# A change to a kernel

A Trainium2 kernel in Tile for eight cores. Each change is traced through the code before it is run; then its result is given, and at the end why.

## The reference

~~~python
import numpy as np
import jax
import jax.numpy as jnp
def _softmax(x, axis=-1):
    return jax.nn.softmax(x, axis=axis)
def _gelu(x):
    return jax.nn.gelu(x, approximate=True)
def _silu(x):
    return jax.nn.silu(x)
def _sigmoid(x):
    return jax.nn.sigmoid(x)
def _layernorm(x, axis=-1, eps=1e-05):
    m = jnp.mean(x, axis=axis, keepdims=True)
    v = jnp.var(x, axis=axis, keepdims=True)
    return (x - m) / jnp.sqrt(v + eps)
def _scatter_add(tgt, idx, src, axis=0):
    return tgt.at[idx].add(src)
def _segment_sum(src, seg, n):
    return jax.ops.segment_sum(src, seg, n)
kernel_name = 'mk_flamingo_gated_d1_seqx_r8_7691e2'
def setup_float32(seed: int=0):
    np.random.seed(seed)
    _w = jnp.asarray
    def _rec_inputs():
        import jax
        import jax.numpy as jnp
        _rk = jax.random.key(0)
        x = -0.0002928 + 1 * jax.random.normal(jax.random.fold_in(_rk, 1), (8, 56, 128), jnp.float32)
        _lenS = 56 - jax.random.randint(jax.random.fold_in(_rk, 7), (8,), 0, max(1, 56 // 4) + 1, jnp.int32)
        _lenS2 = 1500 - jax.random.randint(jax.random.fold_in(_rk, 8), (8,), 0, max(1, 1500 // 4) + 1, jnp.int32)
        _ctx_1024P = jax.random.normal(jax.random.fold_in(_rk, 11), (8, 16, 128), jnp.float32)
        _ctx_1024c = jax.random.dirichlet(jax.random.fold_in(_rk, 511), 0.3 * jnp.ones((16,), jnp.float32), (8, 1500))
        _ctx_1024t = jnp.einsum('bsk,bkd->bsd', _ctx_1024c, _ctx_1024P)
        _ctx_1024t = _ctx_1024t * jax.lax.rsqrt(jnp.mean(jnp.square(_ctx_1024t)) + 1e-12) * 0.953939
        ctx_1024 = 2.81802e-05 + 1.00001 * (_ctx_1024t + 0.3 * jax.random.normal(jax.random.fold_in(_rk, 611), (8, 1500, 128), jnp.float32))
        _g = jax.random.normal(jax.random.fold_in(_rk, 9001), (2, 1), jnp.float32)
        _g = jnp.sign(_g) * jnp.maximum(jnp.abs(_g), 1.0) + (_g == 0) * 1.0
        g_xattn = _g[0]
        g_ffn = _g[1]
        return (x, ctx_1024, g_xattn, g_ffn)
    x, ctx_1024, g_xattn, g_ffn = _rec_inputs()
    def _L0_xattn_setup():
        import jax, jax.numpy as jnp
        import numpy as np
        D_MODEL = 128
        N_HEADS = 16
        HEAD_DIM = D_MODEL // N_HEADS
        key = jax.random.key(0)
        k1, k2, k3, k4, k5, k6 = jax.random.split(key, 6)
        B, T_q, T_kv = (4, 128, 512)
        s = 1.0 / np.sqrt(D_MODEL)
        return {'query': jax.random.normal(k1, (B, T_q, D_MODEL), dtype=jnp.float32), 'kv_source': jax.random.normal(k2, (B, T_kv, D_MODEL), dtype=jnp.float32), 'w_q': jax.random.normal(k3, (D_MODEL, D_MODEL), dtype=jnp.float32) * s, 'w_k': jax.random.normal(k4, (D_MODEL, D_MODEL), dtype=jnp.float32) * s, 'w_v': jax.random.normal(k5, (D_MODEL, D_MODEL), dtype=jnp.float32) * s, 'w_o': jax.random.normal(k6, (D_MODEL, D_MODEL), dtype=jnp.float32) * s}
    _L0_xattn_all = _L0_xattn_setup()
    _L0_xattn_in = {k: v for k, v in _L0_xattn_all.items() if k in ('w_q', 'w_k', 'w_v', 'w_o')}
    del _L0_xattn_all
    def _L0_ffn_setup():
        import jax, jax.numpy as jnp
        import numpy as np
        H = 128
        F = 512
        E = 8
        TOP_K = 2
        B, S = (1, 256)
        key = jax.random.key(0)
        k0, k1, k2, k3 = jax.random.split(key, 4)
        hidden_states = jax.random.normal(k0, (B, S, H), dtype=jnp.float32)
        gate_w = jax.random.normal(k1, (E, H), dtype=jnp.float32) * 0.02
        gate_up_w = jax.random.normal(k2, (E, 2 * F, H), dtype=jnp.float32) * 0.02
        down_w = jax.random.normal(k3, (E, H, F), dtype=jnp.float32) * 0.02
        return {'hidden_states': hidden_states, 'gate_w': gate_w, 'gate_up_w': gate_up_w, 'down_w': down_w}
    _L0_ffn_all = _L0_ffn_setup()
    _L0_ffn_in = {k: v for k, v in _L0_ffn_all.items() if k in ('gate_w', 'gate_up_w', 'down_w')}
    del _L0_ffn_all
    return {'x': x, 'ctx_1024': ctx_1024, 'g_xattn': g_xattn, 'g_ffn': g_ffn, 'L0_xattn_w_q': _L0_xattn_in['w_q'], 'L0_xattn_w_k': _L0_xattn_in['w_k'], 'L0_xattn_w_v': _L0_xattn_in['w_v'], 'L0_xattn_w_o': _L0_xattn_in['w_o'], 'L0_ffn_gate_w': _L0_ffn_in['gate_w'], 'L0_ffn_gate_up_w': _L0_ffn_in['gate_up_w'], 'L0_ffn_down_w': _L0_ffn_in['down_w']}
def reference_float32(x, ctx_1024, g_xattn, g_ffn, L0_xattn_w_q, L0_xattn_w_k, L0_xattn_w_v, L0_xattn_w_o, L0_ffn_gate_w, L0_ffn_gate_up_w, L0_ffn_down_w):
    import jax
    import jax.numpy as jnp
    def _L0_xattn_ref(query, kv_source, w_q, w_k, w_v, w_o):
        import jax, jax.numpy as jnp
        import numpy as np
        D_MODEL = 128
        N_HEADS = 16
        HEAD_DIM = D_MODEL // N_HEADS
        B, T_q, _ = query.shape
        T_kv = kv_source.shape[1]
        q = (query @ w_q.T).reshape(B, T_q, N_HEADS, HEAD_DIM)
        k = (kv_source @ w_k.T).reshape(B, T_kv, N_HEADS, HEAD_DIM)
        v = (kv_source @ w_v.T).reshape(B, T_kv, N_HEADS, HEAD_DIM)
        scale = HEAD_DIM ** (-0.5)
        attn = jax.nn.softmax(jnp.einsum('bqhd,bkhd->bhqk', q, k) * scale, axis=-1)
        out = jnp.einsum('bhqk,bkhd->bqhd', attn, v).reshape(B, T_q, D_MODEL)
        return out @ w_o.T
    def _L0_ffn_ref(hidden_states, gate_w, gate_up_w, down_w):
        import jax, jax.numpy as jnp
        import numpy as np
        H = 128
        F = 512
        E = 8
        TOP_K = 2
        B, S = (1, 256)
        b, s, h = hidden_states.shape
        x = hidden_states.reshape(-1, h)
        router_logits = x @ gate_w.T
        probs = jax.nn.softmax(router_logits.astype(jnp.float32), axis=-1)
        topw, sel = jax.lax.top_k(probs, TOP_K)
        topw = topw / jnp.sum(topw, axis=-1, keepdims=True)
        topw = topw.astype(x.dtype)
        combine = jnp.sum(jax.nn.one_hot(sel, E, dtype=x.dtype) * topw[..., None], axis=1)
        gu = jnp.einsum('th,efh->etf', x, gate_up_w)
        gate, up = (gu[..., :F], gu[..., F:])
        hact = up * jax.nn.gelu(gate, approximate=False)
        expert_out = jnp.einsum('etf,ehf->eth', hact, down_w)
        out = jnp.einsum('eth,te->th', expert_out, combine)
        return out.reshape(b, s, h)
    x = x + jnp.tanh(g_xattn[0]) * _L0_xattn_ref(_layernorm(x, axis=-1), ctx_1024, L0_xattn_w_q, L0_xattn_w_k, L0_xattn_w_v, L0_xattn_w_o)
    x = x + jnp.tanh(g_ffn[0]) * _L0_ffn_ref(_layernorm(x, axis=-1), L0_ffn_gate_w, L0_ffn_gate_up_w, L0_ffn_down_w)
    return x
_drawn_inputs = setup_float32
def setup_float32(seed=0):
    import zlib
    import numpy as np
    out = dict(_drawn_inputs(seed))
    spreads = {}
    factors = {'L0_ffn_gate_w': 8.0, 'L0_ffn_gate_up_w': 7.562, 'L0_ffn_down_w': 7.538}
    for name, (base, spread) in spreads.items():
        noise = np.random.default_rng([zlib.crc32(name.encode()), seed]).standard_normal(out[name].shape)
        drawn = base * np.exp(spread * noise) if base else spread * noise
        out[name] = jnp.asarray(drawn.astype(out[name].dtype))
    for name, factor in factors.items():
        out[name] = (out[name] * factor).astype(out[name].dtype)
    return out
def setup_inputs():
    return {k: jnp.asarray(v).astype(jnp.bfloat16) for k, v in setup_float32(0).items()}
def reference(**inputs):
    out = reference_float32(**{k: v.astype(jnp.float32) for k, v in inputs.items()})
    return jax.tree.map(lambda v: v.astype(jnp.bfloat16), out)
~~~

## The kernel

This version passes the check below.

~~~python
import math
from concourse import mybir
BF = mybir.dt.bfloat16
F32 = mybir.dt.float32
ACTF = mybir.ActivationFunctionType
ALU = mybir.AluOpType
ENG = mybir.EngineType
T, S, D, H, HD = 56, 1500, 128, 16, 8
E, F = 8, 512
TP = 64
KS = 128
KT = 12
ROWS = [min(KS, S - k * KS) for k in range(KT)]
EPS = 1e-5
BANK = 2048
def input_shard_spec():
    sh = ("core_a", "core_b", "hbm")
    return {"x": (sh, None, None), "ctx_1024": (sh, None, None)}
def kernel(tc, ins, outs):
    nc = tc.nc
    x_in, ctx_in = ins["x"], ins["ctx_1024"]
    out = outs[0]
    pe, ve, ac, gp = nc.tensor, nc.vector, nc.scalar, nc.gpsimd
    with (
        tc.sbuf_pool(name="sb", bufs=1) as sb,
        tc.psum_pool(name="ps", bufs=1) as ps,
    ):
        def bank(name, b, n=1, dt=F32):
            per = 512 if dt == F32 else 1024
            shape = [128, per] if n == 1 else [128, n, per]
            return ps.tile(shape, dt, name=name, offset=b * BANK)
        def sbt(shape, dt, name):
            return sb.tile(shape, dt, name=name)
        with tc.manual_schedule(engines={ENG.PE, ENG.Activation, ENG.DVE, ENG.Pool, ENG.SP}):
            ac.preload_act_table_set("natural_log_exp_and_others")
            x_t = sbt([T, D], BF, "x_t")
            nc.sync.dma_start(out=x_t[:], in_=x_in[0])
            ctxT = sbt([128, 1536], BF, "ctxT")
            nc.sync.dma_start_transpose(out=ctxT[:, 0:512], in_=ctx_in[0, 0:512, :])
            nc.sync.dma_start_transpose(out=ctxT[:, 512:1488], in_=ctx_in[0, 512:1488, :])
            ctxT2 = sbt([128, 16], BF, "ctxT2")
            nc.sync.dma_start_transpose(out=ctxT2[:, :], in_=ctx_in[0, 1484:1500, :])
            wq_t = sbt([128, 128], BF, "wq_t")
            ac.dma_start(out=wq_t[:], in_=ins["L0_xattn_w_q"][:, :])
            wk_t = sbt([128, 128], BF, "wk_t")
            ac.dma_start(out=wk_t[:], in_=ins["L0_xattn_w_k"][:, :])
            onesb = sbt([128, 128], BF, "onesb")
            gp.memset(onesb[:], 1.0)
            idb = sbt([128, 128], BF, "idb")
            gp.affine_select(out=idb[:], in_=onesb[:], pattern=[[-1, 128]], compare_op=ALU.is_equal, fill=0.0, base=0, channel_multiplier=1)
            wv_t = sbt([128, 128], BF, "wv_t")
            gp.dma_start(out=wv_t[:], in_=ins["L0_xattn_w_v"][:, :])
            m16 = sbt([128, H, T], BF, "m16")
            m16a = sbt([128, H, T], BF, "m16a")
            ve.memset(m16a[:], 1.0)
            wrm = sbt([128, 512], BF, "wrm")
            ve.memset(wrm[:], 0.5)
            gp.affine_select(out=m16[:], in_=m16a[:], pattern=[[-8, H], [0, T]], compare_op=ALU.is_ge, fill=0.0, base=0, channel_multiplier=1)
            gp.affine_select(out=m16[:], in_=m16[:], pattern=[[8, H], [0, T]], compare_op=ALU.is_ge, fill=0.0, base=7, channel_multiplier=-1)
            g_t = sbt([128, 2], BF, "g_t")
            gp.dma_start(out=g_t[:, 0:1], in_=ins["g_xattn"][:].partition_broadcast(128))
            gp.dma_start(out=g_t[:, 1:2], in_=ins["g_ffn"][:].partition_broadcast(128))
            wo_t = sbt([128, 128], BF, "wo_t")
            gp.dma_start(out=wo_t[:], in_=ins["L0_xattn_w_o"][:, :])
            gw_t = sbt([E, 128], BF, "gw_t")
            gp.dma_start(out=gw_t[:], in_=ins["L0_ffn_gate_w"][:, :])
            vv = sbt([128, KT, 8, 17], BF, "vv")
            gp.memset(vv[:, :, :, 16:17], 1.0)
            pbuf = [sbt([128, H, TP], BF, f"pbuf{i}") for i in range(3)]
            for i in range(3):
                gp.memset(pbuf[i][:, :, T:TP], 1.0)
            onesd = sbt([128, 128], F32, "onesd")
            gp.memset(onesd[:], 1.0 / D)
            idf = sbt([128, 128], F32, "idf")
            gp.tensor_copy(idf[:], idb[:])
            pm = sbt([128, 2], F32, "pm")
            gp.memset(pm[:], 1.0)
            ccb = sbt([128, E], BF, "ccb")
            gp.memset(ccb[:], 0.0)
            guT = sbt([128, E * 2 * F], BF, "guT")
            gu_flat = ins["L0_ffn_gate_up_w"][:, :, :].rearrange("e f h -> (e f) h")
            for i in range(4):
                nc.sync.dma_start_transpose(out=guT[:, i * 2048:(i + 1) * 2048], in_=gu_flat[i * 2048:(i + 1) * 2048, :])
            dnT = sbt([128, 4, E * 128], BF, "dnT")
            dn_flat = ins["L0_ffn_down_w"][:, :, :].rearrange("e h f -> (e h) f")
            for i in range(2):
                nc.sync.dma_start_transpose(out=dnT[:, :, i * 512:(i + 1) * 512], in_=dn_flat[i * 512:(i + 1) * 512, :])
            nwarm = [0]
            def warm(b, n, cols=512):
                for _ in range(n):
                    w = ps.tile([128, 512], F32, name=f"warm{nwarm[0]}", offset=b * BANK)
                    nwarm[0] += 1
                    pe.matmul(w[:, 0:cols], lhsT=wrm[:, 0:128], rhs=wrm[:, 0:cols], start=True, stop=True)
            def mm(o, l, r, start=True, stop=True, **kw):
                pe.matmul(o, lhsT=l, rhs=r, start=start, stop=stop, **kw)
            warm(7, 5)
            t_wq = bank("t_wq", 0, dt=BF)
            pe.transpose(t_wq[:, 0:128], wq_t[:], idb[:])
            t_wk = bank("t_wk", 1, dt=BF)
            pe.transpose(t_wk[:, 0:128], wk_t[:], idb[:])
            st = sbt([T, 6], F32, "st")
            mv = sbt([T, 2], F32, "mv")
            lnv = sbt([T, 1], F32, "lnv")
            rs = sbt([T, 1], F32, "rs")
            ve.bn_stats(out=st[:], in_=x_t[:])
            ve.bn_aggr(out=mv[:], in_=st[:])
            epsb = sbt([128, 1], F32, "epsb")
            ve.memset(epsb[:], EPS)
            ac.activation(lnv[:], mv[:, 1:2], ACTF.Ln, bias=epsb[0:T, :])
            ac.activation(rs[:], lnv[:], ACTF.Exp, scale=-0.5)
            wqT = sbt([128, 128], BF, "wqT")
            ve.tensor_copy(wqT[:], t_wq[:, 0:128])
            wkT = sbt([128, 128], BF, "wkT")
            ve.tensor_copy(wkT[:], t_wk[:, 0:128])
            xn = sbt([T, D], BF, "xn")
            ve.tensor_scalar(out=xn[:], in0=x_t[:], scalar1=mv[:, 0:1], scalar2=rs[:], op0=ALU.subtract, op1=ALU.mult)
            warm(7, 1)
            t_xn = bank("t_xn", 2, dt=BF)
            pe.transpose(t_xn[:, 0:T], xn[:], idb[0:T, 0:T])
            xnT = sbt([128, T], BF, "xnT")
            ve.tensor_copy(xnT[:], t_xn[:, 0:T])
            kT = sbt([128, 1536], BF, "kT")
            def kproj(c, b):
                n = min(512, S - c * 512)
                kp = bank(f"kp{c}", b)
                mm(kp[:, 0:n], wkT[:], ctxT[:, c * 512:c * 512 + n])
                return kp, n
            kp0, _ = kproj(0, 5)
            ac.copy(kT[:, 0:512], kp0[:, :])
            q_ps = bank("q_ps", 3)
            mm(q_ps[:, 0:T], wqT[:], xnT[:])
            qs = sbt([128, T], BF, "qs")
            ve.tensor_scalar_mul(out=qs[:], in0=q_ps[:, 0:T], scalar1=1.0 / math.sqrt(HD))
            qbd = sbt([128, H, T], BF, "qbd")
            for r in range(2):
                ve.tensor_tensor(out=qbd[:, 8 * r:8 * r + 8, :], in0=qs[:].unsqueeze(1).broadcast_to([128, 8, T]),
                                 in1=m16[:, 8 * r:8 * r + 8, :], op=ALU.mult)
            qb = qbd[:].rearrange("p a b -> p (a b)")
            def scores(k):
                s = bank(f"s{k}", 2 * (k % 3), 2)
                n = ROWS[k]
                for r in range(2):
                    mm(s[0:n, r, 0:448], kT[:, k * KS:k * KS + n], qb[:, 448 * r:448 * (r + 1)])
                return s
            def expo(k, s, halves=False):
                n = ROWS[k]
                p = pbuf[k % 3]
                if halves:
                    for r in range(2):
                        ac.activation(p[0:n, 8 * r:8 * r + 8, 0:T], s[0:n, r, 0:448].rearrange("p (a b) -> p a b", a=8), ACTF.Exp)
                else:
                    ac.activation(p[0:n].rearrange("p (r a) b -> p r a b", r=2)[:, :, :, 0:T],
                                  s[0:n, :, 0:448].rearrange("p r (a b) -> p r a b", a=8), ACTF.Exp)
            def vproj(c, b):
                vp = bank(f"vp{c}", b)
                for i in range(4):
                    k = 4 * c + i
                    mm(vp[0:ROWS[k], i * 128:(i + 1) * 128], ctxT[:, k * KS:k * KS + ROWS[k]], wvT[:])
                return vp
            def vevac(c, vp):
                def cp(r, a, b_):
                    ve.tensor_copy(vv[0:r, 4 * c + a:4 * c + b_, :, 0:16], vp[0:r, a * 128:b_ * 128].rearrange("p (k c d) -> p k c d", k=b_ - a, d=16))
                if c < 2:
                    cp(128, 0, 4)
                else:
                    cp(128, 0, 3)
                    cp(ROWS[11], 3, 4)
            acc = bank("acc", 6)
            def attnv(k):
                n = ROWS[k]
                p = pbuf[k % 3]
                for c in range(8):
                    mm(acc[:, c * 17:(c + 1) * 17], p[0:n, 2 * c:2 * c + 2, :].rearrange("p a b -> p (a b)"), vv[0:n, k, c, :],
                       start=(k == 0 and c == 0), stop=(k == KT - 1), skip_group_check=True)
            st_ = {}
            st_[0] = scores(0)
            expo(0, st_[0], True)
            t_wv = bank("t_wv", 7, dt=BF)
            pe.transpose(t_wv[:, 0:128], wv_t[:], idb[:])
            wvT = sbt([128, 128], BF, "wvT")
            ve.tensor_copy(wvT[:], t_wv[:, 0:128])
            st_[1] = scores(1)
            expo(1, st_[1])
            vp0 = vproj(0, 7)
            vevac(0, vp0)
            st_[2] = scores(2)
            expo(2, st_[2])
            attnv(0)
            ve.tensor_copy(ctxT[:, 1488:1500], ctxT2[:, 4:16])
            st_[3] = scores(3)
            expo(3, st_[3])
            kp1, _ = kproj(1, 7)
            ve.tensor_copy(kT[:, 512:1024], kp1[:, :])
            eg = sbt([128, 2], F32, "eg")
            ac.activation(eg[:], g_t[:], ACTF.Exp, scale=2.0)
            eg1 = sbt([128, 2], F32, "eg1")
            tg = sbt([128, 2], F32, "tg")
            attnv(1)
            st_[4] = scores(4)
            expo(4, st_[4])
            vp1 = vproj(1, 7)
            vevac(1, vp1)
            attnv(2)
            st_[5] = scores(5)
            expo(5, st_[5])
            kp2, n2 = kproj(2, 7)
            ve.tensor_copy(kT[:, 1024:1500], kp2[:, 0:n2])
            attnv(3)
            st_[6] = scores(6)
            expo(6, st_[6])
            vp2 = vproj(2, 7)
            vevac(2, vp2)
            attnv(4)
            st_[7] = scores(7)
            expo(7, st_[7])
            ve.tensor_scalar_add(out=eg1[:], in0=eg[:], scalar1=1.0)
            ve.reciprocal(tg[:], eg1[:])
            ve.tensor_scalar(out=tg[:], in0=tg[:], scalar1=-2.0, scalar2=1.0, op0=ALU.mult, op1=ALU.add)
            t_wo = bank("t_wo", 7, dt=BF)
            pe.transpose(t_wo[:, 0:128], wo_t[:], idb[:])
            hm = sbt([128, 2], F32, "hm")
            m16s = m16[:, :, 0:1].rearrange("p (c h) one -> p h (c one)", h=2)
            ve.reduce_sum(out=hm[:], in_=m16s, axis=mybir.AxisListType.X)
            wos = sbt([128, 1], F32, "wos")
            ve.reduce_sum(out=wos[:], in_=t_wo[:, 0:128], axis=mybir.AxisListType.X)
            ve.tensor_scalar_mul(out=wos[:], in0=wos[:], scalar1=1.0 / D)
            woN = sbt([128, 2, 128], BF, "woN")
            woC = sbt([128, 2, 128], BF, "woC")
            for hh in range(2):
                ve.tensor_scalar_mul(out=woN[:, hh, :], in0=t_wo[:, 0:128], scalar1=hm[:, hh:hh + 1])
                ve.tensor_scalar(out=woC[:, hh, :], in0=t_wo[:, 0:128], scalar1=wos[:], scalar2=hm[:, hh:hh + 1], op0=ALU.subtract, op1=ALU.mult)
            attnv(5)
            st_[8] = scores(8)
            expo(8, st_[8])
            xc = sbt([T, D], F32, "xc")
            ve.tensor_scalar_sub(out=xc[:], in0=x_t[:], scalar1=mv[:, 0:1])
            t_xc = bank("t_xc", 7)
            pe.transpose(t_xc[:, 0:T], xc[:], idf[0:T, 0:T])
            xcT = sbt([128, T], F32, "xcT")
            ve.tensor_copy(xcT[:], t_xc[:, 0:T])
            attnv(6)
            st_[9] = scores(9)
            expo(9, st_[9])
            t_gw = bank("t_gw", 7, dt=BF)
            pe.transpose(t_gw[:, 0:E], gw_t[:], idb[0:E, 0:E])
            gwT = sbt([128, E], F32, "gwT")
            ve.tensor_copy(gwT[:], t_gw[:, 0:E])
            attnv(7)
            st_[10] = scores(10)
            expo(10, st_[10])
            attnv(8)
            st_[11] = scores(11)
            expo(11, st_[11])
            attnv(9)
            attnv(10)
            warm(0, 2)
            attnv(11)
            accv = acc[:, 0:136].rearrange("p (c d) -> p c d", c=8)
            ri = sbt([128, 8], F32, "ri")
            ve.reciprocal(ri[:], accv[:, :, 16])
            on = sbt([128, 8, 16], BF, "on")
            ve.tensor_tensor(out=on[:], in0=accv[:, :, 0:16], in1=ri[:].unsqueeze(2).broadcast_to([128, 8, 16]), op=ALU.mult)
            warm(0, 2)
            t_on = bank("t_on", 1, dt=BF)
            pe.transpose(t_on[:, 0:128], on[:].rearrange("p a b -> p (a b)"), idb[:])
            onT = sbt([128, 128], BF, "onT")
            ve.tensor_copy(onT[:], t_on[:, 0:128])
            warm(0, 1)
            oc = bank("oc", 2)
            for hh in range(2):
                mm(oc[:, 0:T], woC[:, hh, :], onT[:, hh * TP:hh * TP + T], start=(hh == 0), stop=(hh == 1))
            x1c = sbt([128, T], F32, "x1c")
            ve.scalar_tensor_tensor(out=x1c[:], in0=oc[:, 0:T], scalar=tg[:, 0:1], in1=xcT[:], op0=ALU.mult, op1=ALU.add)
            sq = sbt([128, T], F32, "sq")
            ve.tensor_tensor(out=sq[:], in0=x1c[:], in1=x1c[:], op=ALU.mult)
            onat = bank("onat", 3)
            for hh in range(2):
                mm(onat[0:T, 0:128], onT[:, hh * TP:hh * TP + T], woN[:, hh, :], start=(hh == 0), stop=(hh == 1))
            vb = bank("vb", 4)
            mm(vb[:, 0:T], onesd[:], sq[:])
            lg = bank("lg", 5)
            mm(lg[0:T, 0:E], x1c[:], gwT[:])
            vt = bank("vt", 7)
            mm(vt[0:T, 0:1], sq[:], onesd[:, 0:1])
            lb = sbt([128, T], F32, "lb")
            ac.activation(lb[:], vb[:, 0:T], ACTF.Ln, bias=epsb[:])
            lt = sbt([T, 1], F32, "lt")
            ac.activation(lt[:], vt[0:T, 0:1], ACTF.Ln, bias=epsb[0:T, :])
            rb = sbt([128, T], F32, "rb")
            ac.activation(rb[:], lb[:], ACTF.Exp, scale=-0.5)
            rt = sbt([T, 1], F32, "rt")
            ac.activation(rt[:], lt[:], ACTF.Exp, scale=-0.5)
            mx = sbt([T, 8], F32, "mx")
            ve.max(out=mx[:], in_=lg[0:T, 0:E])
            dl = sbt([T, 1], F32, "dl")
            ve.tensor_tensor(out=dl[:], in0=mx[:, 1:2], in1=mx[:, 0:1], op=ALU.subtract)
            ex = sbt([T, 1], F32, "ex")
            ac.activation(ex[:], dl[:], ACTF.Exp, scale=rt[:])
            x2b = sbt([128, T], BF, "x2b")
            ve.tensor_tensor(out=x2b[:], in0=x1c[:], in1=rb[:], op=ALU.mult)
            s1 = sbt([T, E], F32, "s1")
            ve.tensor_scalar(out=s1[:], in0=lg[0:T, 0:E], scalar1=mx[:, 0:1], scalar2=None, op0=ALU.is_ge)
            p1 = sbt([T, E], F32, "p1")
            ve.scalar_tensor_tensor(out=p1[:], in0=lg[0:T, 0:E], scalar=mx[:, 1:2], in1=s1[:], op0=ALU.is_ge, op1=ALU.subtract)
            p2 = sbt([T, E], F32, "p2")
            ve.tensor_tensor(out=p2[:], in0=s1[:], in1=p1[:], op=ALU.subtract)
            den = sbt([T, 1], F32, "den")
            ve.tensor_scalar_add(out=den[:], in0=ex[:], scalar1=1.0)
            w1 = sbt([T, 1], F32, "w1")
            ve.reciprocal(w1[:], den[:])
            ve.scalar_tensor_tensor(out=ccb[0:T, :], in0=p2[:], scalar=w1[:], in1=p1[:], op0=ALU.mult, op1=ALU.add)
            x1 = sbt([T, D], F32, "x1")
            ve.scalar_tensor_tensor(out=x1[:], in0=onat[0:T, 0:128], scalar=tg[0:T, 0:1], in1=x_t[:], op0=ALU.mult, op1=ALU.add)
            warm(6, 4)
            G, U = [], []
            for i in range(4):
                G.append(bank(f"G{i}", i))
            cb = bank("cb", 7)
            def ffn_mm(dst, i, half, rhs):
                for ei in range(2):
                    e = 2 * i + ei
                    for fc in range(4):
                        col = e * 1024 + half * 512 + fc * 128
                        mm(dst[:, (ei * 4 + fc) * T:(ei * 4 + fc + 1) * T], guT[:, col:col + 128], rhs(e))
            gl = [sbt([128, 448], BF, f"gl{i}") for i in range(4)]
            for i in range(4):
                ffn_mm(G[i], i, 0, lambda e: x2b[:])
                ac.activation(gl[i][:], G[i][:, 0:448], ACTF.Gelu)
            for e in range(E):
                mm(cb[:, e * T:(e + 1) * T], ccb[:, e:e + 1].broadcast_to([128, 128]), idb[:, 0:T])
            xs = sbt([128, E, T], BF, "xs")
            for r in range(2):
                ve.tensor_tensor(out=xs[:, 4 * r:4 * r + 4, :], in0=cb[:, 224 * r:224 * r + 224].rearrange("p (a b) -> p a b", a=4),
                                 in1=x2b[:].unsqueeze(1).broadcast_to([128, 4, T]), op=ALU.mult)
            hb = [sbt([128, 8, T], BF, f"hb{i}") for i in range(4)]
            for i in range(4):
                u = bank(f"U{i}", [4, 5, 6, 7][i])
                ffn_mm(u, i, 1, lambda e: xs[:, e, :])
                ve.tensor_tensor(out=hb[i][:].rearrange("p a b -> p (a b)"), in0=u[:, 0:448], in1=gl[i][:], op=ALU.mult)
            y_ps = bank("y_ps", 0)
            for i in range(4):
                for ei in range(2):
                    e = 2 * i + ei
                    for fc in range(4):
                        mm(y_ps[0:T, 0:128], hb[i][:, ei * 4 + fc, :], dnT[:, fc, e * 128:(e + 1) * 128],
                           start=(e == 0 and fc == 0), stop=(e == E - 1 and fc == 3))
            yo = sbt([T, D], BF, "yo")
            ve.scalar_tensor_tensor(out=yo[:], in0=y_ps[0:T, 0:128], scalar=tg[0:T, 1:2], in1=x1[:], op0=ALU.mult, op1=ALU.add)
            every = sbt([T, 8, D], BF, "every")
            with tc.collective(replica_groups=[list(range(8))], shared_outs=[every[:]], sems=1) as cc_:
                (recv,) = cc_.sems
                inc = cc_.remote_dma_broadcast_einops(every[:], yo[:], remote_sem=recv, repeat="R p f -> S p R f")
                cc_.wait_inc(recv, inc, acquire=[every[:]])
            nc.sync.dma_start(out=out[:, :, :].rearrange("r p f -> p r f"), in_=every[:])
~~~

## The check

Each version is built for the chip and then run in the instruction-level simulator with its race detector on. The run must end, and the outputs must be finite and agree with the reference within bounds. A version can fail by a data race, a semaphore race, a deadlock, NaN or inf, wrong values, a read of memory that it has not written, or a refusal by the build. The simulator fills memory that was never written with NaN and refuses most reads of bytes that still belong to an earlier tile. Tile gives a tile its slot at its first write; tiles of one tag take their slots in the order in which the code first writes them, while other ready work may be reordered; a deadlock over slots is found when the kernel is built. The race detector takes semaphore waits and drains, with what follows from them, as order. Queue order serves between TensorE's matmuls and transposes, except in the row-tile case below; on another engine it does not order a compute instruction's write after an earlier compute instruction's read, whatever the distance. It also counts as data races, when nothing orders them, two engines on one PSUM bank and 32-partition quadrant, reads included; two matmuls from different row tiles of one tiling mode into one bank and quadrant; and two Pool instructions in which different Q7 cores both read or both write the same 16 partitions, the cores being counted from each operand's start partition. A wait on an engine's compute instruction covers its earlier compute instructions. Most reads of SBUF or PSUM bytes last written under another tensor's name are refused, padding included.

## Change 1, to the kernel above

~~~diff
--- before.py
+++ after.py
@@ -40,23 +40,26 @@
             nc.sync.dma_start_transpose(out=ctxT[:, 512:1488], in_=ctx_in[0, 512:1488, :])
             ctxT2 = sbt([128, 16], BF, "ctxT2")
             nc.sync.dma_start_transpose(out=ctxT2[:, :], in_=ctx_in[0, 1484:1500, :])
+            wk_t = sbt([128, 128], BF, "wk_t")
+            gp.dma_start(out=wk_t[:], in_=ins["L0_xattn_w_k"][:, :])
             wq_t = sbt([128, 128], BF, "wq_t")
             ac.dma_start(out=wq_t[:], in_=ins["L0_xattn_w_q"][:, :])
-            wk_t = sbt([128, 128], BF, "wk_t")
-            ac.dma_start(out=wk_t[:], in_=ins["L0_xattn_w_k"][:, :])
+            wv_t = sbt([128, 128], BF, "wv_t")
+            ac.dma_start(out=wv_t[:], in_=ins["L0_xattn_w_v"][:, :])
+            wrm = sbt([128, 128], BF, "wrm")
+            ve.memset(wrm[:], 0.5)
+            epsb = sbt([128, 1], F32, "epsb")
+            ve.memset(epsb[:], EPS)
             onesb = sbt([128, 128], BF, "onesb")
             gp.memset(onesb[:], 1.0)
             idb = sbt([128, 128], BF, "idb")
             gp.affine_select(out=idb[:], in_=onesb[:], pattern=[[-1, 128]], compare_op=ALU.is_equal, fill=0.0, base=0, channel_multiplier=1)
-            wv_t = sbt([128, 128], BF, "wv_t")
-            gp.dma_start(out=wv_t[:], in_=ins["L0_xattn_w_v"][:, :])
+            ms = sbt([128, H], BF, "ms")
+            gp.affine_select(out=ms[:], in_=onesb[:, 0:H], pattern=[[-8, H]], compare_op=ALU.is_ge, fill=0.0, base=0, channel_multiplier=1)
+            gp.affine_select(out=ms[:], in_=ms[:], pattern=[[8, H]], compare_op=ALU.is_ge, fill=0.0, base=7, channel_multiplier=-1)
             m16 = sbt([128, H, T], BF, "m16")
-            m16a = sbt([128, H, T], BF, "m16a")
-            ve.memset(m16a[:], 1.0)
-            wrm = sbt([128, 512], BF, "wrm")
-            ve.memset(wrm[:], 0.5)
-            gp.affine_select(out=m16[:], in_=m16a[:], pattern=[[-8, H], [0, T]], compare_op=ALU.is_ge, fill=0.0, base=0, channel_multiplier=1)
-            gp.affine_select(out=m16[:], in_=m16[:], pattern=[[8, H], [0, T]], compare_op=ALU.is_ge, fill=0.0, base=7, channel_multiplier=-1)
+            for r in range(2):
+                ve.tensor_copy(m16[:, 8 * r:8 * r + 8, :], ms[:, 8 * r:8 * r + 8].unsqueeze(2).broadcast_to([128, 8, T]))
             g_t = sbt([128, 2], BF, "g_t")
             gp.dma_start(out=g_t[:, 0:1], in_=ins["g_xattn"][:].partition_broadcast(128))
             gp.dma_start(out=g_t[:, 1:2], in_=ins["g_ffn"][:].partition_broadcast(128))
@@ -66,17 +69,17 @@
             gp.dma_start(out=gw_t[:], in_=ins["L0_ffn_gate_w"][:, :])
             vv = sbt([128, KT, 8, 17], BF, "vv")
             gp.memset(vv[:, :, :, 16:17], 1.0)
-            pbuf = [sbt([128, H, TP], BF, f"pbuf{i}") for i in range(3)]
-            for i in range(3):
+            pbuf = [sbt([128, H, TP], BF, f"pbuf{i}") for i in range(4)]
+            for i in range(4):
                 gp.memset(pbuf[i][:, :, T:TP], 1.0)
-            onesd = sbt([128, 128], F32, "onesd")
+            onesd = sbt([128, 128], BF, "onesd")
             gp.memset(onesd[:], 1.0 / D)
             idf = sbt([128, 128], F32, "idf")
             gp.tensor_copy(idf[:], idb[:])
-            pm = sbt([128, 2], F32, "pm")
-            gp.memset(pm[:], 1.0)
             ccb = sbt([128, E], BF, "ccb")
             gp.memset(ccb[:], 0.0)
+            sq = sbt([128, 128], BF, "sq")
+            gp.memset(sq[:], 1.0)
             guT = sbt([128, E * 2 * F], BF, "guT")
             gu_flat = ins["L0_ffn_gate_up_w"][:, :, :].rearrange("e f h -> (e f) h")
             for i in range(4):
@@ -85,36 +88,32 @@
             dn_flat = ins["L0_ffn_down_w"][:, :, :].rearrange("e h f -> (e h) f")
             for i in range(2):
                 nc.sync.dma_start_transpose(out=dnT[:, :, i * 512:(i + 1) * 512], in_=dn_flat[i * 512:(i + 1) * 512, :])
-            nwarm = [0]
-            def warm(b, n, cols=512):
+            def warm(name, b, n, cols=512):
+                w = bank(name, b)
                 for _ in range(n):
-                    w = ps.tile([128, 512], F32, name=f"warm{nwarm[0]}", offset=b * BANK)
-                    nwarm[0] += 1
-                    pe.matmul(w[:, 0:cols], lhsT=wrm[:, 0:128], rhs=wrm[:, 0:cols], start=True, stop=True)
+                    pe.matmul(w[:, 0:cols].rearrange("p (a b) -> p a b", b=128), lhsT=wrm[:, :],
+                              rhs=wrm[:].unsqueeze(1).broadcast_to([128, cols // 128, 128]), start=True, stop=True)
             def mm(o, l, r, start=True, stop=True, **kw):
                 pe.matmul(o, lhsT=l, rhs=r, start=start, stop=stop, **kw)
-            warm(7, 5)
+            warm("w0", 7, 6)
+            t_wk = bank("t_wk", 1, dt=BF)
+            pe.transpose(t_wk[:, 0:128], wk_t[:], idb[:])
             t_wq = bank("t_wq", 0, dt=BF)
             pe.transpose(t_wq[:, 0:128], wq_t[:], idb[:])
-            t_wk = bank("t_wk", 1, dt=BF)
-            pe.transpose(t_wk[:, 0:128], wk_t[:], idb[:])
             st = sbt([T, 6], F32, "st")
             mv = sbt([T, 2], F32, "mv")
             lnv = sbt([T, 1], F32, "lnv")
             rs = sbt([T, 1], F32, "rs")
             ve.bn_stats(out=st[:], in_=x_t[:])
             ve.bn_aggr(out=mv[:], in_=st[:])
-            epsb = sbt([128, 1], F32, "epsb")
-            ve.memset(epsb[:], EPS)
             ac.activation(lnv[:], mv[:, 1:2], ACTF.Ln, bias=epsb[0:T, :])
             ac.activation(rs[:], lnv[:], ACTF.Exp, scale=-0.5)
-            wqT = sbt([128, 128], BF, "wqT")
-            ve.tensor_copy(wqT[:], t_wq[:, 0:128])
             wkT = sbt([128, 128], BF, "wkT")
             ve.tensor_copy(wkT[:], t_wk[:, 0:128])
             xn = sbt([T, D], BF, "xn")
             ve.tensor_scalar(out=xn[:], in0=x_t[:], scalar1=mv[:, 0:1], scalar2=rs[:], op0=ALU.subtract, op1=ALU.mult)
-            warm(7, 1)
+            wqT = sbt([128, 128], BF, "wqT")
+            ve.tensor_copy(wqT[:], t_wq[:, 0:128])
             t_xn = bank("t_xn", 2, dt=BF)
             pe.transpose(t_xn[:, 0:T], xn[:], idb[0:T, 0:T])
             xnT = sbt([128, T], BF, "xnT")
@@ -144,7 +143,7 @@
                 return s
             def expo(k, s, halves=False):
                 n = ROWS[k]
-                p = pbuf[k % 3]
+                p = pbuf[k % 4]
                 if halves:
                     for r in range(2):
                         ac.activation(p[0:n, 8 * r:8 * r + 8, 0:T], s[0:n, r, 0:448].rearrange("p (a b) -> p a b", a=8), ACTF.Exp)
@@ -168,140 +167,110 @@
             acc = bank("acc", 6)
             def attnv(k):
                 n = ROWS[k]
-                p = pbuf[k % 3]
+                p = pbuf[k % 4]
                 for c in range(8):
                     mm(acc[:, c * 17:(c + 1) * 17], p[0:n, 2 * c:2 * c + 2, :].rearrange("p a b -> p (a b)"), vv[0:n, k, c, :],
                        start=(k == 0 and c == 0), stop=(k == KT - 1), skip_group_check=True)
+            eg = sbt([128, 2], F32, "eg")
+            tg = sbt([128, 2], F32, "tg")
+            hm = sbt([128, 2], F32, "hm")
+            wos = sbt([128, 1], F32, "wos")
+            woN = sbt([128, 2, 128], BF, "woN")
+            woC = sbt([128, 2, 128], BF, "woC")
+            xc = sbt([T, D], F32, "xc")
+            xcT = sbt([128, T], F32, "xcT")
+            gwT = sbt([128, E], F32, "gwT")
+            def ins_v1():
+                vevac(1, vproj(1, 7))
+            def ins_k2():
+                kp2, n2 = kproj(2, 7)
+                ve.tensor_copy(kT[:, 1024:1500], kp2[:, 0:n2])
+            def ins_v2():
+                vevac(2, vproj(2, 7))
+            def ins_wo():
+                t_wo = bank("t_wo", 7, dt=BF)
+                pe.transpose(t_wo[:, 0:128], wo_t[:], idb[:])
+                ac.activation(eg[:], g_t[:], ACTF.Exp, scale=2.0)
+                ve.tensor_scalar_add(out=tg[:], in0=eg[:], scalar1=1.0)
+                ve.reciprocal(tg[:], tg[:])
+                ve.tensor_scalar(out=tg[:], in0=tg[:], scalar1=-2.0, scalar2=1.0, op0=ALU.mult, op1=ALU.add)
+                ve.reduce_sum(out=hm[:], in_=ms[:].rearrange("p (c h) -> p h c", h=2), axis=mybir.AxisListType.X)
+                ve.reduce_sum(out=wos[:], in_=t_wo[:, 0:128], axis=mybir.AxisListType.X)
+                ve.tensor_scalar_mul(out=wos[:], in0=wos[:], scalar1=1.0 / D)
+                for hh in range(2):
+                    ve.tensor_scalar_mul(out=woN[:, hh, :], in0=t_wo[:, 0:128], scalar1=hm[:, hh:hh + 1])
+                    ve.tensor_scalar(out=woC[:, hh, :], in0=t_wo[:, 0:128], scalar1=wos[:], scalar2=hm[:, hh:hh + 1], op0=ALU.subtract, op1=ALU.mult)
+                ve.tensor_scalar_sub(out=xc[:], in0=x_t[:], scalar1=mv[:, 0:1])
+            def ins_xc():
+                t_xc = bank("t_xc", 7)
+                pe.transpose(t_xc[:, 0:T], xc[:], idf[0:T, 0:T])
+                ve.tensor_copy(xcT[:], t_xc[:, 0:T])
+            def ins_gw():
+                t_gw = bank("t_gw", 7, dt=BF)
+                pe.transpose(t_gw[:, 0:E], gw_t[:], idb[0:E, 0:E])
+                ve.tensor_copy(gwT[:], t_gw[:, 0:E])
+            inserts = {0: ins_v1, 1: ins_k2, 2: ins_v2, 4: ins_wo, 6: ins_xc, 7: ins_gw}
             st_ = {}
             st_[0] = scores(0)
             expo(0, st_[0], True)
+            st_[1] = scores(1)
+            expo(1, st_[1])
             t_wv = bank("t_wv", 7, dt=BF)
             pe.transpose(t_wv[:, 0:128], wv_t[:], idb[:])
             wvT = sbt([128, 128], BF, "wvT")
             ve.tensor_copy(wvT[:], t_wv[:, 0:128])
-            st_[1] = scores(1)
-            expo(1, st_[1])
-            vp0 = vproj(0, 7)
-            vevac(0, vp0)
             st_[2] = scores(2)
             expo(2, st_[2])
-            attnv(0)
-            ve.tensor_copy(ctxT[:, 1488:1500], ctxT2[:, 4:16])
-            st_[3] = scores(3)
-            expo(3, st_[3])
+            vevac(0, vproj(0, 7))
             kp1, _ = kproj(1, 7)
             ve.tensor_copy(kT[:, 512:1024], kp1[:, :])
-            eg = sbt([128, 2], F32, "eg")
-            ac.activation(eg[:], g_t[:], ACTF.Exp, scale=2.0)
-            eg1 = sbt([128, 2], F32, "eg1")
-            tg = sbt([128, 2], F32, "tg")
-            attnv(1)
-            st_[4] = scores(4)
-            expo(4, st_[4])
-            vp1 = vproj(1, 7)
-            vevac(1, vp1)
-            attnv(2)
-            st_[5] = scores(5)
-            expo(5, st_[5])
-            kp2, n2 = kproj(2, 7)
-            ve.tensor_copy(kT[:, 1024:1500], kp2[:, 0:n2])
-            attnv(3)
-            st_[6] = scores(6)
-            expo(6, st_[6])
-            vp2 = vproj(2, 7)
-            vevac(2, vp2)
-            attnv(4)
-            st_[7] = scores(7)
-            expo(7, st_[7])
-            ve.tensor_scalar_add(out=eg1[:], in0=eg[:], scalar1=1.0)
-            ve.reciprocal(tg[:], eg1[:])
-            ve.tensor_scalar(out=tg[:], in0=tg[:], scalar1=-2.0, scalar2=1.0, op0=ALU.mult, op1=ALU.add)
-            t_wo = bank("t_wo", 7, dt=BF)
-            pe.transpose(t_wo[:, 0:128], wo_t[:], idb[:])
-            hm = sbt([128, 2], F32, "hm")
-            m16s = m16[:, :, 0:1].rearrange("p (c h) one -> p h (c one)", h=2)
-            ve.reduce_sum(out=hm[:], in_=m16s, axis=mybir.AxisListType.X)
-            wos = sbt([128, 1], F32, "wos")
-            ve.reduce_sum(out=wos[:], in_=t_wo[:, 0:128], axis=mybir.AxisListType.X)
-            ve.tensor_scalar_mul(out=wos[:], in0=wos[:], scalar1=1.0 / D)
-            woN = sbt([128, 2, 128], BF, "woN")
-            woC = sbt([128, 2, 128], BF, "woC")
-            for hh in range(2):
-                ve.tensor_scalar_mul(out=woN[:, hh, :], in0=t_wo[:, 0:128], scalar1=hm[:, hh:hh + 1])
-                ve.tensor_scalar(out=woC[:, hh, :], in0=t_wo[:, 0:128], scalar1=wos[:], scalar2=hm[:, hh:hh + 1], op0=ALU.subtract, op1=ALU.mult)
-            attnv(5)
-            st_[8] = scores(8)
-            expo(8, st_[8])
-            xc = sbt([T, D], F32, "xc")
-            ve.tensor_scalar_sub(out=xc[:], in0=x_t[:], scalar1=mv[:, 0:1])
-            t_xc = bank("t_xc", 7)
-            pe.transpose(t_xc[:, 0:T], xc[:], idf[0:T, 0:T])
-            xcT = sbt([128, T], F32, "xcT")
-            ve.tensor_copy(xcT[:], t_xc[:, 0:T])
-            attnv(6)
-            st_[9] = scores(9)
-            expo(9, st_[9])
-            t_gw = bank("t_gw", 7, dt=BF)
-            pe.transpose(t_gw[:, 0:E], gw_t[:], idb[0:E, 0:E])
-            gwT = sbt([128, E], F32, "gwT")
-            ve.tensor_copy(gwT[:], t_gw[:, 0:E])
-            attnv(7)
-            st_[10] = scores(10)
-            expo(10, st_[10])
-            attnv(8)
-            st_[11] = scores(11)
-            expo(11, st_[11])
-            attnv(9)
-            attnv(10)
-            warm(0, 2)
-            attnv(11)
+            ve.tensor_copy(ctxT[:, 1488:1500], ctxT2[:, 4:16])
+            for k in range(KT):
+                if k + 3 < KT:
+                    st_[k + 3] = scores(k + 3)
+                    expo(k + 3, st_[k + 3])
+                attnv(k)
+                if k in inserts:
+                    inserts[k]()
             accv = acc[:, 0:136].rearrange("p (c d) -> p c d", c=8)
             ri = sbt([128, 8], F32, "ri")
             ve.reciprocal(ri[:], accv[:, :, 16])
             on = sbt([128, 8, 16], BF, "on")
             ve.tensor_tensor(out=on[:], in0=accv[:, :, 0:16], in1=ri[:].unsqueeze(2).broadcast_to([128, 8, 16]), op=ALU.mult)
-            warm(0, 2)
             t_on = bank("t_on", 1, dt=BF)
             pe.transpose(t_on[:, 0:128], on[:].rearrange("p a b -> p (a b)"), idb[:])
             onT = sbt([128, 128], BF, "onT")
             ve.tensor_copy(onT[:], t_on[:, 0:128])
-            warm(0, 1)
             oc = bank("oc", 2)
             for hh in range(2):
                 mm(oc[:, 0:T], woC[:, hh, :], onT[:, hh * TP:hh * TP + T], start=(hh == 0), stop=(hh == 1))
             x1c = sbt([128, T], F32, "x1c")
             ve.scalar_tensor_tensor(out=x1c[:], in0=oc[:, 0:T], scalar=tg[:, 0:1], in1=xcT[:], op0=ALU.mult, op1=ALU.add)
-            sq = sbt([128, T], F32, "sq")
-            ve.tensor_tensor(out=sq[:], in0=x1c[:], in1=x1c[:], op=ALU.mult)
+            ve.tensor_tensor(out=sq[:, 0:T], in0=x1c[:], in1=x1c[:], op=ALU.mult)
             onat = bank("onat", 3)
             for hh in range(2):
                 mm(onat[0:T, 0:128], onT[:, hh * TP:hh * TP + T], woN[:, hh, :], start=(hh == 0), stop=(hh == 1))
             vb = bank("vb", 4)
-            mm(vb[:, 0:T], onesd[:], sq[:])
+            mm(vb[:, 0:T], onesd[:], sq[:, 0:T])
+            mm(vb[:, T:T + 1], sq[:], onesd[:, 0:1])
             lg = bank("lg", 5)
             mm(lg[0:T, 0:E], x1c[:], gwT[:])
-            vt = bank("vt", 7)
-            mm(vt[0:T, 0:1], sq[:], onesd[:, 0:1])
-            lb = sbt([128, T], F32, "lb")
-            ac.activation(lb[:], vb[:, 0:T], ACTF.Ln, bias=epsb[:])
-            lt = sbt([T, 1], F32, "lt")
-            ac.activation(lt[:], vt[0:T, 0:1], ACTF.Ln, bias=epsb[0:T, :])
-            rb = sbt([128, T], F32, "rb")
+            lb = sbt([128, T + 1], F32, "lb")
+            ac.activation(lb[:], vb[:, 0:T + 1], ACTF.Ln, bias=epsb[:])
+            rb = sbt([128, T + 1], F32, "rb")
             ac.activation(rb[:], lb[:], ACTF.Exp, scale=-0.5)
-            rt = sbt([T, 1], F32, "rt")
-            ac.activation(rt[:], lt[:], ACTF.Exp, scale=-0.5)
             mx = sbt([T, 8], F32, "mx")
             ve.max(out=mx[:], in_=lg[0:T, 0:E])
             dl = sbt([T, 1], F32, "dl")
             ve.tensor_tensor(out=dl[:], in0=mx[:, 1:2], in1=mx[:, 0:1], op=ALU.subtract)
             ex = sbt([T, 1], F32, "ex")
-            ac.activation(ex[:], dl[:], ACTF.Exp, scale=rt[:])
-            x2b = sbt([128, T], BF, "x2b")
-            ve.tensor_tensor(out=x2b[:], in0=x1c[:], in1=rb[:], op=ALU.mult)
+            ac.activation(ex[:], dl[:], ACTF.Exp, scale=rb[0:T, T:T + 1])
             s1 = sbt([T, E], F32, "s1")
             ve.tensor_scalar(out=s1[:], in0=lg[0:T, 0:E], scalar1=mx[:, 0:1], scalar2=None, op0=ALU.is_ge)
             p1 = sbt([T, E], F32, "p1")
             ve.scalar_tensor_tensor(out=p1[:], in0=lg[0:T, 0:E], scalar=mx[:, 1:2], in1=s1[:], op0=ALU.is_ge, op1=ALU.subtract)
+            x2b = sbt([128, T], BF, "x2b")
+            ve.tensor_tensor(out=x2b[:], in0=x1c[:], in1=rb[:, 0:T], op=ALU.mult)
             p2 = sbt([T, E], F32, "p2")
             ve.tensor_tensor(out=p2[:], in0=s1[:], in1=p1[:], op=ALU.subtract)
             den = sbt([T, 1], F32, "den")
@@ -311,11 +280,6 @@
             ve.scalar_tensor_tensor(out=ccb[0:T, :], in0=p2[:], scalar=w1[:], in1=p1[:], op0=ALU.mult, op1=ALU.add)
             x1 = sbt([T, D], F32, "x1")
             ve.scalar_tensor_tensor(out=x1[:], in0=onat[0:T, 0:128], scalar=tg[0:T, 0:1], in1=x_t[:], op0=ALU.mult, op1=ALU.add)
-            warm(6, 4)
-            G, U = [], []
-            for i in range(4):
-                G.append(bank(f"G{i}", i))
-            cb = bank("cb", 7)
             def ffn_mm(dst, i, half, rhs):
                 for ei in range(2):
                     e = 2 * i + ei
@@ -323,20 +287,28 @@
                         col = e * 1024 + half * 512 + fc * 128
                         mm(dst[:, (ei * 4 + fc) * T:(ei * 4 + fc + 1) * T], guT[:, col:col + 128], rhs(e))
             gl = [sbt([128, 448], BF, f"gl{i}") for i in range(4)]
-            for i in range(4):
+            G = [bank(f"G{i}", i) for i in range(4)]
+            cb = bank("cb", 7)
+            xs = sbt([128, E, T], BF, "xs")
+            def gate(i):
                 ffn_mm(G[i], i, 0, lambda e: x2b[:])
                 ac.activation(gl[i][:], G[i][:, 0:448], ACTF.Gelu)
+            gate(0)
+            gate(1)
             for e in range(E):
                 mm(cb[:, e * T:(e + 1) * T], ccb[:, e:e + 1].broadcast_to([128, 128]), idb[:, 0:T])
-            xs = sbt([128, E, T], BF, "xs")
             for r in range(2):
                 ve.tensor_tensor(out=xs[:, 4 * r:4 * r + 4, :], in0=cb[:, 224 * r:224 * r + 224].rearrange("p (a b) -> p a b", a=4),
                                  in1=x2b[:].unsqueeze(1).broadcast_to([128, 4, T]), op=ALU.mult)
+            gate(2)
+            gate(3)
             hb = [sbt([128, 8, T], BF, f"hb{i}") for i in range(4)]
             for i in range(4):
                 u = bank(f"U{i}", [4, 5, 6, 7][i])
                 ffn_mm(u, i, 1, lambda e: xs[:, e, :])
-                ve.tensor_tensor(out=hb[i][:].rearrange("p a b -> p (a b)"), in0=u[:, 0:448], in1=gl[i][:], op=ALU.mult)
+                for r in ([0, 1] if i == 3 else [None]):
+                    sl = slice(0, 448) if r is None else slice(224 * r, 224 * r + 224)
+                    ve.tensor_tensor(out=hb[i][:].rearrange("p a b -> p (a b)")[:, sl], in0=u[:, sl], in1=gl[i][:, sl], op=ALU.mult)
             y_ps = bank("y_ps", 0)
             for i in range(4):
                 for ei in range(2):
~~~

### Trace

1. Hunks in order.
- Loads and constants: `wk_t` moves to the Pool queue, `wv_t` to the ACT queue; `wrm` shrinks to [128,128]; `epsb` is set earlier; new `ms` [128,16]; `m16` is filled by two DVE copies; `m16a` goes.
- `pbuf` becomes 4 buffers; `onesd` becomes bf16; `pm` goes; `sq` becomes bf16 [128,128], preset to 1.0 by Pool.
- `warm` writes one tile repeatedly with a broadcast `rhs`; one call is left (bank 7, six matmuls). The `wk` and `wq` transposes swap; `wqT` moves after `xn`.
- `expo` and `attnv` index `k % 4`.
- The unrolled schedule becomes a loop with `inserts`, all on bank 7; `tg` is computed in place; `hm` comes from `ms`.
- Tail: `vt` merges into column T of `vb`; `lt` and `rt` merge into `lb` and `rb`.
- FFN: `cb` and `xs` fall between gates 1 and 2; the last `hb` is split in two.

2. Mask. Is `ms` right and written before it is read? `onesb` is fully set, and `onesb[:, 0:H]` is [128,16]. The first select keeps p − 8h ≥ 0, the second 7 + 8h − p ≥ 0, so h = p // 8 survives, as in the former mask. Both selects are Pool instructions whose operands start at partition 0; each core reads what it wrote itself. `m16[:, 8r:8r+8, :]` from `ms` broadcast along T fills heads 0–7, then 8–15, so all of [128,16,56] is written before `qbd`. The in-place select and the cross-engine read go through tracked tiles.

3. `hm`. `ms[:].rearrange("p (c h) -> p h c", h=2)` is [128,2,8], reduced over X to [128,2] in fp32. The input is bf16 but the output is fp32, so a low-precision accumulation refusal has no object. The value is 1 where head parity matches, as before.

4. `warm`. Is the shape legal? `w[:, 0:512]` becomes [128,4,128] and `rhs` [128,4,128] with a zero step; 512 fp32 output columns are one bank, which the Trainium skill's PSUM page sets as the limit for one matmul. `wrm` is fully set by `ve.memset`. All six have `start=True`, and nobody reads `w`. The next user of bank 7 is `t_wv`, also PE, so writes follow in queue order. Every other `warm(` call with the old signature is deleted: (7,1), (0,2) twice, (0,1) and (6,4).

5. Start-up order. PE runs `t_wk`, `t_wq`, `t_xn`, `kp0`, `q_ps`, `scores(0)`. DVE runs `wkT`, `xn`, `wqT`, `xnT`, `qs`, `qbd`. Does either block the other? `xn` needs `rs` from ACT, which needs `mv` and `epsb`, both earlier. `kp0` needs `wkT`, and `q_ps` needs `wqT` and `xnT`. Each producer comes earlier in its own queue, so no cycle forms. `scores(0)` takes banks 0–1 after both weight copies; `scores(1)` takes 2–3 after `xnT` and `qs`; `scores(2)` takes 4–5 after the ACT copy of `kp0`.

6. Loop by hand. Before it, `scores(0..2)`, `vproj(0)`, `kproj(1)` and the tail copy into `ctxT` are issued.
- k=0: `scores(3)` uses `kT[:, 384:512]`, in banks 0–1, after `expo(0)`. `expo(3)` fills `pbuf[3]`. `attnv(0)` reads `pbuf[0]` and `vv` k=0. Then `ins_v1` fills `vv` 4–7.
- k=1: `scores(4)` needs columns 512–639; `kp1` was copied to 512–1023. `expo(4)` writes `pbuf[0]` after `attnv(0)`. `ins_k2` writes `kT[:, 1024:1500]`.
- k=2: `scores(5)`, then `ins_v2` writes `vv` 8–11.
- k=5: `scores(8)` uses 1024–1151, written at k=1; `attnv(5)` uses `vv` 5, written at k=0.
- k=8: `scores(11)`, n = 92, columns 1408–1499; `expo(11)` reuses `pbuf[3]`, last read by `attnv(7)`.
- k=11: only `attnv(11)`, with `vv` rows 0–91 from the separate `cp(ROWS[11], 3, 4)`.
All twelve blocks are covered, and `start` still falls only on k=0, c=0.

7. Could the new buffer carry unwritten padding? `for i in range(4)` sets `pbuf[i][:, :, T:TP]` for index 3 too, and `expo` writes 0:T for n rows; `attnv` reads the same n rows. Closed.

8. Context tail. `ctxT[:, 1488:1500]` is copied from `ctxT2[:, 4:16]` before the loop; its first users are `kproj(2)` at k=1 and `vproj(2)` at k=2. `kproj(1)` stops at column 1024.

9. Bank 7 chain: `w0`, `t_wv`, `vp0`, `kp1`, `vp1`, `kp2`, `vp2`, `t_wo`, `t_xc`, `t_gw`, `cb`, `U3`. Does one block the next? Each is consumed by DVE immediately after its write in the text. In `ins_wo` DVE also waits for `eg`, which ACT issues after `expo(7)`; `scores(7)` precedes `t_wo` on PE. No wait leads backwards. `tg` in place is elementwise, and 1 − 2/(e^{2g}+1) is kept.

10. `vb`. Can the second `start=True` harm the first result? `mm(vb[:, T:T + 1], sq[:], onesd[:, 0:1])` clears bits in the bank, but the skill says only bits are cleared, not data, and columns 0–55 are not accumulated further. Operands are both bf16, and 1/128 is exact. `sq` columns 56–127 are 1.0 from Pool, so output rows 56–127 are 1 and `Ln` stays finite. Column 56 of rows 0–55 is each token's variance. `lb` reads exactly the 57 written columns.

11. Does bf16 `sq` cost accuracy? Each square errs by at most about 0.4 %, and the sum over 128 averages this down; the root halves it. Expert choice uses `lg`, still fp32 from `x1c` and `gwT`, so ranks are untouched. `scale=rb[0:T, T:T + 1]` is a legal fp32 [56,1] pointer from partition 0.

12. `sq` preset: Pool writes it all, then DVE writes 0:56 and PE reads all of it. One tile name throughout, with a tracked write-after-write between engines.

13. FFN. G0–G3 take banks 0–3, formerly scores, `t_on`, `oc`, `onat`; `x1` reads `onat` before gate 3 writes. `cb` needs `ccb`, whose DVE chain comes earlier. U0 takes bank 4 after `lb`, U1 bank 5 after the `lg` readers, U2 bank 6 after `on`, U3 bank 7 after both `xs` reads. `y_ps` follows the Gelu on G0. For i = 3, slices 0–224 and 224–448 fill all of `hb[3]`; 4·56 = 224 lies on an `fc` group boundary.

14. Names: `eg1`, `m16s`, `vt`, `lt`, `rt`, `pm` have no remaining use. `wvT` is bound before `vproj` is called. No `ins_*` name hides `ins`. SBUF does not grow: the 2 KiB for `pbuf[3]` per partition is outweighed by `m16a` and the smaller `wrm`.

15. Weighing: no fault was found. The riskiest new access is the full-width read of `sq` as a stationary operand; `gp.memset(sq[:], 1.0)` closes it. The remaining doubt is a builder rule on the broadcast moving operand in `warm`. The forecast is a pass.

Verdict before the run: it passes the check (chance of passing: 86 in 100).

### Result

The version passed the check.

## Why change 1 passed

A near version gave wrong values:

~~~text
AssertionError: relative error 3.033804e-01 > 2e-2
assert 0.30338040721131954 < 0.02
~~~

From that version to this one:

~~~diff
--- before.py
+++ after.py
@@ -70,6 +70,6 @@
             vv = sbt([128, KT, 8, 17], BF, "vv")
             gp.memset(vv[:, :, :, 16:17], 1.0)
-            pbuf = [sbt([128, H, TP], BF, f"pbuf{i}") for i in range(3)]
-            for i in range(3):
+            pbuf = [sbt([128, H, TP], BF, f"pbuf{i}") for i in range(4)]
+            for i in range(4):
                 gp.memset(pbuf[i][:, :, T:TP], 1.0)
             onesd = sbt([128, 128], BF, "onesd")
@@ -144,5 +144,5 @@
             def expo(k, s, halves=False):
                 n = ROWS[k]
-                p = pbuf[k % 3]
+                p = pbuf[k % 4]
                 if halves:
                     for r in range(2):
@@ -168,5 +168,5 @@
             def attnv(k):
                 n = ROWS[k]
-                p = pbuf[k % 3]
+                p = pbuf[k % 4]
                 for c in range(8):
                     mm(acc[:, c * 17:(c + 1) * 17], p[0:n, 2 * c:2 * c + 2, :].rearrange("p a b -> p (a b)"), vv[0:n, k, c, :],
~~~

The easiest place to break is the reuse of `pbuf` in the new loop. It issues `expo(k + 3, st_[k + 3])` before `attnv(k)`, so block k's probabilities must survive the write for block k+3. Tile's dependency tracking keeps the order in which the code writes the accesses to a `pbuf` tile, so too few of these hand-indexed buffers gives wrong data here without any race.

With `p = pbuf[k % 4]` the slots differ: `expo(3)` writes slot 3 while `attnv(0)` reads slot 0. `expo(4)` then reuses slot 0 after `attnv(0)`, and `expo(11)` reuses slot 3 after `attnv(7)`.

The near version differs only in 3 buffers and `k % 3`. There (k+3) % 3 equals k % 3, so `expo(3)` overwrites slot 0 before `attnv(0)` reads it. For k = 0 to 8 block k's values are paired with block k+3's probabilities (at k = 8 only rows 0–91, since `ROWS[11]` is 92). Blocks 9 to 11 are right. All the data is finite and written, which fits `relative error 3.033804e-01 > 2e-2`.

In the kernel before the change three buffers sufficed, because `attnv(0)` stood before `expo(3)`. The rule comes from the code's order together with Tile's tracked dependencies.

On a chip. No chip run of this version is shown, and a pass in the simulator leaves that open.

The trace in hindsight. The forecast was right. Step 6 decided it: it ran the loop with slot numbers, with `expo(3)` in `pbuf[3]`, `expo(4)` in `pbuf[0]` after `attnv(0)`, and `expo(11)` after `attnv(7)`; these recount correctly. It did not say that three slots would collide, and step 15 ranked `sq` above this place.

Step 9 is false in "Each is consumed by DVE immediately after its write": its list includes `w0`, which nothing reads, as step 4 says, and `t_wo` is followed first by ACT's `eg`. The conclusion stands.

The pass settles step 15's doubt about the broadcast moving operand in `warm` for this build and simulator, and shows the bf16 `sq` of step 11 within the bounds.

To carry over. When a software pipeline is deepened so that the producer of block k+3 is issued before the consumer of block k, check that the rotating buffer has at least four slots and that producer and consumer use the same modulus.
